# A change to a kernel

A Trainium2 kernel in raw Bass. Each change is traced through the code before it is run; then its result is given, and at the end why.

## The inputs

From the reference program:

~~~python
kernel_name = 'mk_hybrid_d1_jaxref_r8_ed8d17'
~~~

The reference program's inputs, by name, type and shape:

~~~text
L0_attn_a_hidden_states: float32 [2, 2048, 128]
L0_attn_a_Wq: float32 [1024, 128]
L0_attn_a_bq: float32 [1024]
L0_attn_a_Wk: float32 [1024, 128]
L0_attn_a_bk: float32 [1024]
L0_attn_a_Wv: float32 [1024, 128]
L0_attn_a_bv: float32 [1024]
L0_attn_a_Wo: float32 [128, 1024]
L0_attn_a_bo: float32 [128]
L0_attn_b_W: float32 [128, 384]
L0_ffn_w_router: float32 [128, 8]
L0_ffn_w1: float32 [8, 128, 512]
L0_ffn_b1: float32 [8, 512]
L0_ffn_w2: float32 [8, 512, 128]
L0_ffn_b2: float32 [8, 128]
~~~

## The kernel

This version passes the check below. Parts that the changes do not touch are left out, as marked.

~~~python
from contextlib import ExitStack
import concourse.bass as bass
from concourse import mybir
F32 = mybir.dt.float32
U32 = mybir.dt.uint32
I32 = mybir.dt.int32
F32R = mybir.dt.float32r
ALU = mybir.AluOpType
ACT = mybir.ActivationFunctionType
AX_X = mybir.AxisListType.X
P = 128
BATCH, SEQ, HID = 2, 2048, 128
TILES = BATCH * SEQ // P
SB_TILES = 4
SB = SB_TILES * P
NSB = TILES // SB_TILES
# ... lines 17 to 19 left out
CHUNKS = HEADS * HD // P
QBUF = 4
NEG = -1e30
EXPERTS, FFN, TOPK = 8, 512, 2
STEP = 8
HCHUNKS = FFN // P
# ... lines 26 to 34 left out
MASKED = 2.0 ** 53
BTILES = SEQ // P
START = 1
class Memory:
    def __init__(self, nc, ctx):
        self.nc, self.ctx = nc, ctx
    def sb(self, name, shape, dt=F32):
        return self.ctx.enter_context(self.nc.sbuf_tensor(name, shape, dt))
    def psum(self, name, shape, dt=F32):
        return self.ctx.enter_context(self.nc.psum_tensor(name, shape, dt))
    def sem(self, name):
        return self.ctx.enter_context(self.nc.semaphore(name))
class Chain:
    def __init__(self, eng, sem):
        self.eng, self.sem, self.base, self.n = eng, sem, 0, 0
    def enter(self, start, i, per):
        self.base, self.n = start + i * per, 0
    def mark(self, ins):
        self.n += 1
        return ins.then_inc(self.sem, 1)
    def wait(self):
        self.eng.wait_ge(self.sem, START + self.base + self.n)
    def link(self, ins):
        self.mark(ins)
        self.wait()
def stand_alone(eng, s):
    eng.sem_inc(s.s_passed, 1)
NORM = "chain var std xn tp"
ROUTE = NORM + " xs xc lg sh ex both cnt slot total"
EXPERT = "t xT xl w1 w2 h gelu y yb yo"
SIGNALS = {
    "norm0": NORM + " xT high",
# ... lines 67 to 73 stand in the diff
def window_constants(nc, pool, s):
    nc.gpsimd.memset(s.masks[:, :, :], 0.0).then_inc(s.s_mask, 1)
    pool.wait_ge(s.s_mask, 1)
    nc.gpsimd.affine_select(out=s.masks[:, :, 0:P], in_=s.masks[:, :, 0:P], compare_op=ALU.is_ge, fill=NEG,
                            base=0, pattern=[[0, SB_PER_BATCH], [1, P]], channel_multiplier=-1)
    nc.gpsimd.affine_select(out=s.masks[:, :, P:], in_=s.masks[:, :, P:], compare_op=ALU.is_ge, fill=NEG,
# ... lines 80 to 85 left out
    nc.gpsimd.memset(s.V[:, :, :, :, :], 1.0)
def fetch_outputs(sp, s, got):
    parts = s.yt.rearrange("(r t p) d -> r p t d", r=TOPK, p=P)
    for i in range(NSB):
# ... lines 90 to 92 left out
def combine(nc, ch, s, got, i, nth):
    r = slice(i * SB_TILES, (i + 1) * SB_TILES)
    ch.eng.wait_ge(s.fetched[i], 16 * TOPK * nth)
    for k in range(TOPK):
        ch.link(nc.vector.tensor_tensor(s.x[:, r, :], s.x[:, r, :], got[:, k, r, :], ALU.add))
def norm_stage(nc, sems, tag, s, first=False, collect=False):
    with ExitStack() as ctx:
# ... lines 100 to 105 left out
        S = s.signals[f"norm{tag}"]
# ... lines 107 to 114 left out
        if collect:
            @block.sync
            def _(sp):
                fetch_outputs(sp, s, got)
        @block.vector
        def _(dve):
            ch = Chain(dve, S["chain"])
            def statistics(i):
# ... lines 123 to 139 left out
                nc.vector.tensor_scalar(tmp[:, 5, r], tmp[:, 4, r], EPS, None, ALU.add).then_inc(S["var"], 1)
# ... lines 141 to 157 left out
        def _(act):
            if first:
                act.wait_ge(s.s_wqkvo, 64)
                for w, high in ((s.wq, s.wqh), (s.wk, s.wkh)):
                    nc.scalar.copy(high[:, :, :], w[:, :, :]).then_inc(S["high"], 1)
            for i in range(NSB + 1):
                if i < NSB:
                    act.wait_ge(S["var"], START + i + 1)
                    nc.scalar.activation(tmp[:, 0, tiles(i)], tmp[:, 5, tiles(i)], ACT.Sqrt).then_inc(S["std"], 1)
                if i > 0:
                    act.wait_ge(S["tp"], START + i)
                    nc.scalar.copy(s.xT[:, (i - 1) * SB:i * SB], tp[:, (i - 1) % 2, :]).then_inc(S["xT"], 1)
        @block.tensor
        def _(pe):
            pe.wait_ge(s.s_const, CONSTS)
            for i in range(NSB):
                pe.wait_ge(S["xn"], START + i + 1)
                if i >= 2:
                    pe.wait_ge(S["xT"], START + i - 1)
# ... lines 177 to 179 left out
        if first:
            @block.gpsimd
            def _(pool):
                window_constants(nc, pool, s)
                for n, (w, high, low) in enumerate(((s.wq, s.wqh, s.wql), (s.wk, s.wkh, s.wkl))):
                    pool.wait_ge(S["high"], START + n + 1)
# ... lines 186 to 193 stand in the diff
        self.put = [m.sem(f"r_put{tag}{k}") for k in range(bufs)]
        self.stats = sb("stats", [P, SB_TILES, 6])
        self.mean, self.rstd = (sb(n, [P, SB_TILES]) for n in ("mean", "rstd"))
        self.tmp = sb("tmp", [P, 6, SB_TILES])
        self.xs = sb("xs", [P, SB])
        self.xw = sb("xw", [P, bufs, TOPK, SB_TILES, ROW])
        self.sh, self.ex, self.pr, self.top, self.tf, self.both, self.place = (
            sb(n, small) for n in "sh ex pr top tf both place".split())
        self.ti = sb("ti", small, U32)
        self.red = sb("red", [P, 3, SB_TILES])
        self.hot, self.picked = (sb(n, [P, TOPK, SB_TILES, EXPERTS]) for n in ("hot", "picked"))
        self.acc = sb("acc", [P, SB_TILES + 1, EXPERTS])
        self.slotf = sb("slotf", [P, TOPK, SB_TILES])
        self.slot = sb("slot", [P, bufs, TOPK, SB_TILES], U32)
        self.few = sb("few", [P, 7, EXPERTS])
        self.fewi = sb("fewi", [P, 2, EXPERTS], I32)
    def buf(self, g):
        return g % self.bufs if isinstance(g, int) else 0
    def hold(self, eng, signal, value):
        eng.wait_ge(signal, value)
# ... lines 214 to 220 stand in the diff
        self.ch = Chain(dve, self.S["chain"])
        self.ch.enter(0, g, self.LINKS)
    def link(self, ins, alone=False):
        self.ch.link(ins)
        if alone and not isinstance(self.ch.base, int):
            stand_alone(self.ch.eng, self.s)
    def statistics(self, dve, g):
# ... lines 228 to 232 left out
        self.ch.mark(nc.vector.tensor_tensor(tmp[:, 0, :], me, mo, ALU.add))
        self.ch.mark(nc.vector.tensor_tensor(tmp[:, 1, :], me, mo, ALU.subtract))
        self.link(nc.vector.tensor_tensor(tmp[:, 2, :], ve, vo, ALU.add))
        self.ch.mark(nc.vector.tensor_scalar(self.mean[:, :], tmp[:, 0, :], 0.5, None, ALU.mult))
        self.link(nc.vector.scalar_tensor_tensor(tmp[:, 3, :], tmp[:, 1, :], 0.25, tmp[:, 1, :], ALU.mult, ALU.mult))
        self.link(nc.vector.scalar_tensor_tensor(tmp[:, 4, :], tmp[:, 2, :], 1.0 / HID, tmp[:, 3, :], ALU.mult, ALU.add))
        nc.vector.tensor_scalar(tmp[:, 5, :], tmp[:, 4, :], EPS, None, ALU.add).then_inc(self.S["var"], 1)
# ... lines 240 to 242 left out
    def normalise(self, dve, g):
# ... lines 244 to 248 left out
        for t in range(SB_TILES):
            ins = self.nc.vector.tensor_scalar(
                self.xw[:, self.buf(g), 0, t, 0:HID], self.tile(g, t),
# ... lines 252 to 258 left out
    def read(self, act, g, tp):
        act.wait_ge(self.S["tp"], START + g + 1)
        self.nc.scalar.copy(self.xs[:, :], tp).then_inc(self.S["xs"], 1)
# ... lines 262 to 267 left out
    def shift(self, dve, g, lg):
        self.hold(dve, self.S["lg"], START + g + 1)
        logits = lg.rearrange("p (t e) -> p t e", e=EXPERTS)
        self.link(self.nc.vector.tensor_reduce(self.red[:, 0, :], logits, AX_X, ALU.max))
        self.nc.vector.tensor_tensor(self.sh[:, :, :], logits, self.red[:, 0, :].unsqueeze(2).to_broadcast(
            [P, SB_TILES, EXPERTS]), ALU.subtract).then_inc(self.S["sh"], 1)
    def exponentials(self, act, g):
        act.wait_ge(self.S["sh"], START + g + 1)
        self.nc.scalar.activation(self.ex[:, :, :], self.sh[:, :, :], ACT.Exp).then_inc(self.S["ex"], 1)
    def order(self, dve, g):
        nc, red, wide = self.nc, self.red, [P, SB_TILES, EXPERTS]
        self.hold(dve, self.S["ex"], START + g + 1)
        self.link(nc.vector.tensor_reduce(red[:, 1, :], self.ex[:, :, :], AX_X, ALU.add))
        self.link(nc.vector.reciprocal(red[:, 2, :], red[:, 1, :]))
        self.link(nc.vector.tensor_tensor(self.pr[:, :, :], self.ex[:, :, :],
                                          red[:, 2, :].unsqueeze(2).to_broadcast(wide), ALU.mult), alone=True)
        for t in range(SB_TILES):
            ins = nc.vector.max(self.top[:, t, :], self.pr[:, t, :])
        self.link(ins, alone=True)
    def choose(self, dve, g):
        nc, wide, copy = self.nc, [P, SB_TILES, EXPERTS], self.nc.vector.tensor_copy
        for t in range(SB_TILES):
            ins = nc.vector.max_index(self.ti[:, t, :], self.top[:, t, :], self.pr[:, t, :])
# ... lines 291 to 297 stand in the diff
        self.link(nc.vector.tensor_tensor(self.hot[:, 1, :, :], self.s.iota[:, :].unsqueeze(1).to_broadcast(wide),
                                          self.tf[:, :, 1:2].to_broadcast(wide), ALU.is_equal))
        self.link(nc.vector.tensor_tensor(self.both[:, :, :], self.hot[:, 0, :, :], self.hot[:, 1, :, :], ALU.add))
    def accumulate(self, dve, g):
        for t in range(SB_TILES):
            self.link(self.nc.vector.tensor_tensor(self.acc[:, t + 1, :], self.acc[:, t, :], self.both[:, t, :], ALU.add))
        dve.sem_inc(self.S["both"], 1)
    def count(self, pe, g, cnt):
# ... lines 306 to 308 left out
        self.nc.tensor.matmul(cnt, self.s.ones[:, :], self.acc[:, 0:SB_TILES, :].rearrange("p t e -> p (t e)"),
                              start=False, stop=True).then_inc(self.S["cnt"], 1)
    def assign(self, dve, g, cnt):
        nc, wide = self.nc, [P, SB_TILES, EXPERTS]
        self.hold(dve, self.S["cnt"], START + g + 1)
        self.ch.mark(nc.vector.tensor_copy(self.acc[:, 0, :], self.acc[:, SB_TILES, :]))
        self.link(nc.vector.tensor_tensor(self.place[:, :, :], cnt.rearrange("p (t e) -> p t e", e=EXPERTS),
                                          self.s.base[:, :].unsqueeze(1).to_broadcast(wide), ALU.add))
    def slots(self, dve, g):
        nc = self.nc
        self.ch.mark(nc.vector.tensor_tensor(self.picked[:, 0, :, :], self.hot[:, 0, :, :], self.place[:, :, :], ALU.mult))
        self.link(nc.vector.tensor_tensor(self.picked[:, 1, :, :], self.hot[:, 1, :, :], self.place[:, :, :], ALU.mult))
        self.link(nc.vector.tensor_reduce(self.slotf[:, :, :], self.picked[:, :, :, :], AX_X, ALU.add))
        nc.vector.tensor_copy(self.slot[:, self.buf(g), :, :], self.slotf[:, :, :]).then_inc(self.S["slot"], 1)
# ... lines 323 to 329 left out
    def second(self, pool, g):
        self.hold(pool, self.S["xn"], START + g + 1)
        rows = self.xw[:, self.buf(g), :, :, :]
        self.nc.gpsimd.tensor_copy(rows[:, 1, :, 0:HID], rows[:, 0, :, 0:HID]).then_inc(self.S["xc"], 1)
    def scatter(self, pool, g, tiles):
        rows = self.s.xg[self.nth].rearrange("j p d -> (j p) d")
        self.hold(pool, self.S["xc"], START + g + 1)
        self.hold(pool, self.S["slot"], START + g + 1)
        for t in tiles:
            for r in range(TOPK):
                self.nc.gpsimd.indirect_dma_start(
                    out=rows, out_offset=bass.IndirectOffsetOnAxis(ap=self.slot[:, self.buf(g), r, t:t + 1], axis=0),
                    in_=self.xw[:, self.buf(g), r, t, :], in_offset=None).then_inc(self.put[self.buf(g)], 16)
    def scattered(self, pool):
        for put in self.put:
            pool.wait_ge(put, 16 * self.primed + 16 * TOPK * TILES // self.bufs)
    def sums(self, pe, total):
        self.nc.tensor.matmul(total, self.s.ones[:, :], self.acc[:, SB_TILES, :], start=True,
                              stop=True).then_inc(self.S["total"], 1)
    def table(self, dve, total, past, skip, emf):
        nc, s, few, fewi, copy = self.nc, self.s, self.few, self.fewi, self.nc.vector.tensor_copy
        ch = self.ch
# ... lines 352 to 373 left out
def tail_stage(nc, sems, s, rt):
    with ExitStack() as ctx:
# ... lines 376 to 382 left out
        S = rt.S
# ... lines 384 to 387 left out
        def _(sp):
            for to, of in s.late:
                sp.dma_start(to, of).then_inc(s.s_late, 16)
        @block.vector
        def _(dve):
# ... lines 393 to 407 left out
        def _(act):
# ... lines 409 to 412 left out
            for e in range(EXPERTS):
                nc.scalar.copy(s.w1h[:, e, :], s.w1[:, e, :]).then_inc(S["high"], 1)
        @block.tensor
        def _(pe):
# ... lines 417 to 421 left out
        def _(pool):
# ... lines 423 to 425 left out
def window_stage(nc, sems, s, rt):
    with ExitStack() as ctx:
# ... lines 428 to 431 left out
        K, V, masks, mask = s.K, s.V, s.masks, s.mask
# ... lines 433 to 435 left out
        pT = m.sb("pT", [P, 2, 2, 2, P])
# ... lines 437 to 442 left out
        ps = m.psum("ps", [P, 2, SB])
        pt = m.psum("pt", [P, 2, 2, 2, P])
        po = m.psum("po", [P, 2, SB])
        pout = m.psum("pout", [P, SB_TILES, P])
        S = s.signals["window"]
# ... lines 448 to 452 left out
        ROOT, TURN, LOGITS, EXPS, COUNT = (2, 2), (3, 2), (3, 3), (4, 0), (5, 2)
# ... lines 454 to 459 left out
        def _(pe):
# ... lines 461 to 480 left out
            def scores(c, b, u, G, first=False):
                if b == 0:
                    pe.wait_ge(S["q_rdy"], START + u + 1)
                    pe.wait_ge(S["k_rdy"], START + u + 1 + CHUNKS)
                for h in range(2):
                    if not first:
                        pe.wait_ge(S["max"], START + 2 * G - 1 + h)
                    r = slice(h * HD, (h + 1) * HD)
                    ins = nc.tensor.matmul(ps[:, h, 0:2 * P], Q[r, c % QBUF, b * P:(b + 1) * P],
                                           K[r, c, b * P:(b + 2) * P], start=True, stop=True)
                ins.then_inc(S["s"], 1)
            def transposes(b, G, first=False):
                pe.wait_ge(S["p"], START + 2 * G + 2)
                if not first:
                    pe.wait_ge(S["pt"], START + G - 1)
# ... lines 496 to 500 left out
            def values(c, b, u, G):
                pe.wait_ge(S["pt"], START + G + 1)
# ... lines 503 to 511 left out
                ins.then_inc(S["pv"], 1)
# ... lines 513 to 529 left out
            pe.sem_inc(S["r"], CHUNKS)
# ... lines 531 to 543 left out
            def turn(sb, routed):
                for c in range(CHUNKS):
                    u, v, vc, vsb = units(sb, c)
                    for b in range(SB_TILES):
                        G = SB_TILES * u + b
# ... lines 549 to 559 left out
                        if routed and (c, b) == TURN:
                            pe.wait_ge(S["pt"], START + G + 1)
# ... lines 562 to 584 left out
        def _(act):
            def probabilities(c, b, G):
                act.wait_ge(S["max"], START + 2 * G + 2)
                for h in range(2):
                    nc.scalar.activation(sc[:, b, h, :], sc[:, b, h, :], ACT.Exp, scale=-1.0,
                                         bias=mx[:, b, h:h + 1],
                                         accum_out=ls[:, c % 2, b, h:h + 1]).then_inc(S["p"], 1)
            def read_pt(b, G, first=False):
                act.wait_ge(S["t"], START + G + 1)
                if not first:
                    act.wait_ge(S["pv"], START + G - 1)
                nc.scalar.copy(pT[:, b % 2, :, :, :], pt[:, b % 2, :, :, :]).then_inc(S["pt"], 1)
            def read_q(v, c, v0=False):
# ... lines 598 to 600 left out
                nc.scalar.activation(lin[:, 0, :], pj[:, :], ACT.Identity, bias=s.bq[:, c:c + 1]).then_inc(S["q_sb"], 1)
            def read_k(v, c, v0=False):
# ... lines 603 to 605 left out
                nc.scalar.activation(lin[:, 1, :], pj[:, :], ACT.Identity, bias=s.bk[:, c:c + 1]).then_inc(S["k_sb"], 1)
            def high_x(sb):
                nc.scalar.copy(xh[:, bass.ds(sb % 2, 1), :].rearrange("p o t -> p (o t)"),
                               s.xT[:, bass.ts(sb % NSB, SB)]).then_inc(S["xh"], 1)
            def read_sums(u):
                act.wait_ge(S["r"], START + u + 1 + CHUNKS)
                act.wait_ge(S["norm"], START + u + 1)
                nc.scalar.copy(rT[:, :], pj[:, :]).then_inc(S["r_sb"], 1)
# ... lines 614 to 621 left out
            def turn(sb, routed):
                for c in range(CHUNKS):
                    u, v, vc, vsb = units(sb, c)
                    for b in range(SB_TILES):
                        G = SB_TILES * u + b
# ... lines 627 to 647 left out
        def _(dve):
            ch = Chain(dve, S["chain"])
            def maxima(c, b, G, first=False):
# ... lines 651 to 654 left out
                for h in range(2):
                    nc.vector.tensor_tensor_reduce(sc[:, b, h, :], ps[:, h, 0:2 * P],
                                                   (mask0 if b == 0 else mask)[:, :], -float(HD) ** -0.5, 3e38,
                                                   ALU.add, ALU.min, mx[:, b, h:h + 1]).then_inc(S["max"], 1)
# ... lines 659 to 665 left out
            def times_cos(sb, which):
                nc.vector.tensor_tensor(lin[:, which, :], lin[:, which, :], s.cos[:, pos(sb)], ALU.mult).then_inc(
                    S["q_cos" if which == 0 else "k_cos"], 1)
            def keep_v(v, c):
                dve.wait_ge(S["v_ps"], START + v + 1)
                dve.wait_ge(S["v_prev"], START + v + 1)
                nc.vector.tensor_tensor(V[:, c, 1:, :, :].rearrange("p t h d -> p t (h d)"),
                                        pj[:, :].rearrange("p (t d) -> p t d", t=SB_TILES),
                                        s.bv[:, c, :].unsqueeze(1).to_broadcast([P, SB_TILES, P]),
                                        ALU.add).then_inc(S["v_sb"], 1)
            def invert(u, c):
                dve.wait_ge(S["p"], START + 2 * SB_TILES * (u + 1))
                nc.vector.reciprocal(rs[:, c % 2, :, :], ls[:, c % 2, :, :]).then_inc(S["rs"], 1)
            def normalise(u, c):
                dve.wait_ge(S["pv"], START + SB_TILES * (u + 1))
                dve.wait_ge(S["out"], START + u + 1)
                dve.wait_ge(S["r_sb"], START + u + 1)
                nc.vector.tensor_tensor(oT[:, :], po[:, c % 2, :], rT[:, :], ALU.mult).then_inc(S["norm"], 1)
            def add_out(sb):
                dve.wait_ge(S["out"], START + CHUNKS * sb + 1)
                dve.wait_ge(S["xs"], START + sb + 1)
                own = s.padded[:, bass.ts(sb, SB_TILES), :]
                nc.vector.tensor_tensor(own, own, pout[:, :, :], ALU.add).then_inc(S["res"], 1)
# ... lines 689 to 691 left out
            dve.sem_inc(S["v_sb"], CHUNKS)
# ... lines 693 to 702 left out
            def turn(sb, routed):
# ... lines 704 to 706 left out
                for c in range(CHUNKS):
                    u, v, vc, vsb = units(sb, c)
                    for b in range(SB_TILES):
                        G = SB_TILES * u + b
# ... lines 711 to 753 left out
        def _(sp):
# ... lines 755 to 763 left out
        def _(pool):
            ch = Chain(pool, S["pool"])
            pool.sem_inc(S["k_rdy"], CHUNKS)
            def low_x(sb):
# ... lines 768 to 770 left out
                nc.gpsimd.tensor_tensor(half[1], s.xT[:, bass.ts(sb % NSB, SB)], half[0].bitcast(F32),
                                        ALU.subtract).then_inc(S["xl"], 1)
            pool.wait_ge(s.s_rope, 64)
            def take_x(sb):
                stand_alone(pool, s)
                nc.gpsimd.tensor_copy(xs[:, :], s.xT[:, bass.ts(sb % NSB, SB)]).then_inc(S["xs"], 1)
            def add_bias(sb):
                own = s.padded[:, bass.ts(sb + 1, SB_TILES), :]
                nc.gpsimd.tensor_tensor(own, own, s.bo[:, :].unsqueeze(1).to_broadcast([P, SB_TILES, HID]), ALU.add)
            take_x(0)
            def rotate(v, c, sb, which):
                pool.wait_ge(S["q_sh" if which == 0 else "k_sh"], START + v + 1)
                stand_alone(pool, s)
                nc.gpsimd.tensor_tensor(rot[:, which, :], rot[:, which, :], s.sin[:, pos(sb)], ALU.mult).then_inc(S["pool"], 1)
                ch.n += 1
                ch.wait()
# ... lines 787 to 790 left out
                nc.gpsimd.tensor_tensor(K[:, c, P:] if which else Q[:, c % QBUF, :], lin[:, which, :],
                                        rot[:, which, :], ALU.add).then_inc(S["k_rdy" if which else "q_rdy"], 1)
# ... lines 793 to 798 left out
            def unit(v, c, sb, spreads=False):
# ... lines 800 to 802 left out
                nc.gpsimd.tensor_copy(K[:, c, 0:P], K[:, c, SB:]).then_inc(S["k_prev"], 1)
                pool.wait_ge(S["v_sb"], START + v + CHUNKS)
                stand_alone(pool, s)
                nc.gpsimd.tensor_copy(V[:, c, 0, :, :], V[:, c, SB_TILES, :, :]).then_inc(S["v_prev"], 1)
# ... lines 807 to 839 left out
def expert_stage(nc, sems, tag, s):
    with ExitStack() as ctx:
# ... lines 842 to 852 left out
        py = m.psum(f"py{tag}", [P, 2, SB])
        S = s.signals[f"experts{tag}"]
# ... lines 855 to 878 left out
        def rows(dram, j):
            return dram[bass.ds(j, 1), :, :].rearrange("o (p r) d -> p (o r) d", r=GROUP // P)
        @block.sync
        def _(sp):
            def fetch(g, k):
                sp.dma_start(xt[:, k, :, :], rows(xg, g)).then_inc(load[k], 16)
# ... lines 885 to 896 left out
        def _(pool):
# ... lines 898 to 910 left out
        def _(pe):
# ... lines 912 to 948 left out
        def _(act):
            def read(j, k):
                act.wait_ge(S["t"], START + j + 1)
                nc.scalar.copy(xh[:, k % 2, :], px[:, 0:GROUP]).then_inc(S["xT"], 1)
            def gelu(j, k, e):
                act.wait_ge(S["h"], START + j + 1)
                for i in range(HCHUNKS):
                    nc.scalar.activation(hT[:, k % 2, i, :], ph[:, k % 2, i, :], ACT.Gelu_apprx_tanh,
                                         bias=s.b1[:, bass.ds(e * HCHUNKS + i, 1)]).then_inc(S["gelu"], 1)
# ... lines 958 to 972 left out
        def _(dve):
# ... lines 974 to 976 left out
            def low_x(j, k):
                dve.wait_ge(S["xT"], START + j + 1)
                nc.vector.tensor_tensor(xl[:, k % 2, :], px[:, 0:GROUP], xh[:, k % 2, :].bitcast(F32),
                                        ALU.subtract).then_inc(S["xl"], 1)
            def second_weights(j, k, e):
                nc.vector.tensor_copy(w2s[:, k % 2, :, :], s.w2[:, e, :, :]).then_inc(S["w2"], 1)
            def keep(j, k, e):
                dve.wait_ge(S["y"], START + j + 1)
                nc.vector.tensor_tensor(yo[:, k % YBUF, :, :], py[:, k % 2, 0:GROUP].rearrange("p (r d) -> p r d", d=P),
                                        s.b2[:, bass.ds(e, 1), :].to_broadcast([P, GROUP // P, HID]),
                                        ALU.add).then_inc(S["yb"], 1)
# ... lines 988 to 1011 left out
            low_x(1, 1)
            second_weights(0, 0, e0)
            steps(dve, body, 2, behind=True)
            dve.wait_ge(put[(GROUPS - 1 - YBUF) % STEP], 32 * (nth * ROUNDS + (GROUPS - 1 - YBUF) // STEP + 1))
            keep(GROUPS - 1, GROUPS - 1, expert(dve, GROUPS - 1))
# ... lines 1017 to 1025 stand in the diff
        U = m.sb("U", [P, UBUF, SB])
        tri = m.sb("tri", [P, P])
# ... lines 1028 to 1035 stand in the diff
        po = m.psum("bpo", [P, 2, SB])
        past, skip = (m.sb(x, [P, GROUPS, EXPERTS]) for x in ("bpast", "bskip"))
# ... lines 1038 to 1055 stand in the diff
        @block.tensor
        def _(pe):
            pe.wait_ge(s.s_late, 64)
            def route(b, g, now):
                for j in at(b, g, TURN):
                    rt.turn(pe, j, bank(now))
                for j in at(b, g, LOGITS):
                    rt.logits(pe, j, bank(now)[:, 0:few])
                for j in at(b, g, COUNT):
                    rt.count(pe, j, bank(now)[:, 0:few])
            def routed(b, g):
                for j in at(b, g - 1, TURN):
                    pe.wait_ge(rt.S["xs"], START + j + 1)
                for j in at(b, g - 1, LOGITS):
                    pe.wait_ge(rt.S["sh"], START + j + 1)
                for j in at(b, g - 1, COUNT):
# ... lines 1072 to 1104 stand in the diff
                    for t in range(n):
# ... lines 1106 to 1122 stand in the diff
                        pe.wait_ge(S["pt"], START + NCH * b + g)
                        route(b, g, g)
                    if g + AHEAD < NCH:
# ... lines 1126 to 1136 stand in the diff
                routed(1, g)
                if at(1, g, TURN) or at(1, g, LOGITS) or at(1, g, COUNT):
                    pe.wait_ge(S["pt"], START + END)
                route(1, g, now)
            rt.sums(pe, ps[:, 0, 0:EXPERTS])
        @block.scalar
        def _(act):
            def route(b, g):
                for j in at(b, g, ROOT):
                    rt.root(act, j)
                for j in at(b, g, EXPS):
                    rt.exponentials(act, j)
                for j in at(b, g, TURN):
# ... lines 1150 to 1156 stand in the diff
                    if a < 4:
                        ins = nc.scalar.copy(kT[:, sl], pp[:, a % 2, :])
                    else:
# ... lines 1160 to 1181 stand in the diff
                    nc.scalar.copy(pT[:, g % 2, 0:n, :], pt[:, g % 2, 0:n, :]).then_inc(S["pt"], 1)
                for g in range(AHEAD - 1):
                    copy(g)
                exponentials(0)
                for g in range(NCH):
                    if g + AHEAD - 1 < NCH:
                        copy(g + AHEAD - 1)
                    if g + 1 < NCH:
                        exponentials(g + 1)
                    read(g)
                    route(b, g)
            for g in range(NCH, NCH + MORE):
                route(1, g)
        @block.vector
# ... lines 1196 to 1202 stand in the diff
                for j in at(b, g, SLOTS):
                    rt.assign(dve, j, bank(g)[:, 0:few])
                    rt.slots(dve, j)
                for j in at(b, g, LOGITS):
                    rt.shift(dve, j, bank(g)[:, 0:few])
                for j in at(b, g, CHOOSE):
                    rt.order(dve, j)
                    rt.choose(dve, j)
                for j in at(b, g, SUM):
                    rt.accumulate(dve, j)
                for j in at(b, g, STATS):
                    ch.wait()
                    rt.statistics(dve, j)
                for j in at(b, g, NORMALISE):
                    rt.normalise(dve, j)
# ... lines 1218 to 1279 stand in the diff
        @block.gpsimd
        def _(pool):
            nc.gpsimd.memset(tri[:, :], 1.0).then_inc(S["tri"], 1)
# ... lines 1283 to 1292 stand in the diff
    pass
def bass_hybrid(nc, hidden, wq, wk, wv, wo, bq, bk, bv, bo, wb, w_router, w1, b1, w2, b2, cos, sin, out):
    with ExitStack() as ctx:
        m = Memory(nc, ctx)
        s = Shared()
        s.padded = m.sb("x", [P, SB_TILES + TILES, HID])
        s.x = s.padded[:, SB_TILES:, :]
        s.xT = m.sb("xT", [P, TILES * P])
        s.ids = m.sb("ids", [P, TOPK, TILES], U32)
# ... lines 1302 to 1305 left out
        s.before = m.sb("before", [P, P])
        s.xg = [nc.dram_tensor(f"xg{n}", [XBLOCKS, GROUP, ROW], F32, kind="Internal").ap() for n in range(2)]
# ... lines 1308 to 1313 left out
        s.ones = m.sb("ones", [P, P])
        s.iota = m.sb("iota", [P, EXPERTS])
        s.bq, s.bk = (m.sb(n, [P, CHUNKS]) for n in ("bq", "bk"))
        s.s_x = [m.sem(f"s_x{i}") for i in range(NSB // 2)]
# ... lines 1318 to 1322 left out
        s.fetched = [m.sem(f"got{i}") for i in range(NSB)]
        s.signals = {stage: {n: m.sem(f"{stage}_{n}") for n in names.split()} for stage, names in SIGNALS.items()}
# ... lines 1325 to 1328 left out
        rt = Router(nc, m, s, 1, 1, 1)
        with ExitStack() as actx:
# ... lines 1331 to 1336 left out
            s.V = a.sb("V", [P, CHUNKS, 1 + SB_TILES, 2, HD])
# ... lines 1338 to 1345 left out
            with nc.Block() as block:
                @block.sync
                def _(sp):
# ... lines 1349 to 1351 left out
                    for to, of in ((s.cos, cos), (s.sin, sin)):
                        sp.dma_start(to[:, :], of).then_inc(s.s_rope, 16)
# ... lines 1354 to 1358 left out
                def _(pe):
                    for of_stage in s.signals.values():
                        for signal in of_stage.values():
                            pe.sem_inc(signal, START)
                @block.scalar
                def _(act):
                    for to, of in ((s.wq, wq), (s.wk, wk), (s.wv, wv), (s.wo, wo)):
                        act.dma_start(to[:, :, :], of).then_inc(s.s_wqkvo, 16)
                    for to, of in small:
                        act.dma_start(to[:, :], of).then_inc(s.s_small, 16)
                @block.gpsimd
                def _(pool):
# ... lines 1371 to 1385 left out
                def _(dve):
# ... lines 1387 to 1407 left out
def last_stage(nc, sems, s, out, s_out):
    with ExitStack() as ctx:
        m = Memory(nc, ctx)
        got = m.sb("got", [P, TOPK, TILES, P])
        S = s.signals["last"]
# ... lines 1413 to 1415 left out
        def _(dve):
            ch = Chain(dve, S["chain"])
            for i in range(NSB):
                combine(nc, ch, s, got, i, 2)
                dve.sem_inc(S["sum"], 1)
        @block.sync
        def _(sp):
            fetch_outputs(sp, s, got)
            for i in range(NSB):
                sp.wait_ge(S["sum"], START + i + 1)
                r = slice(i * SB_TILES, (i + 1) * SB_TILES)
                sp.dma_start(tokens[:, r, :], s.x[:, r, :]).then_inc(s_out, 16)
            sp.wait_ge(s_out, 16 * NSB)
def kernel(**inputs):
# ... lines 1430 to 1436 left out
    rows = (_np.arange(CHUNKS)[:, None] * P + feature[None, :]).reshape(-1)
# ... lines 1438 to 1460 left out
~~~

## The check

Each version is built for the chip and then run in the instruction-level simulator with its race detector on. The run must end, and the outputs must be finite and agree with the reference within bounds. A version can fail by a data race, a semaphore race, a deadlock, NaN or inf, wrong values, a read of memory that it has not written, or a refusal by the build. The simulator fills memory that was never written with NaN and refuses most reads of bytes that still belong to an earlier tile. The race detector takes semaphore waits and drains, with what follows from them, as order. Queue order serves between TensorE's matmuls and transposes, except in the row-tile case below; on another engine it does not order a compute instruction's write after an earlier compute instruction's read, whatever the distance. It also counts as data races, when nothing orders them, two engines on one PSUM bank and 32-partition quadrant, reads included; two matmuls from different row tiles of one tiling mode into one bank and quadrant; and two Pool instructions in which different Q7 cores both read or both write the same 16 partitions, the cores being counted from each operand's start partition. A wait on an engine's compute instruction covers its earlier compute instructions. Most reads of SBUF or PSUM bytes last written under another tensor's name are refused, padding included.

## Change 1, to the kernel above

~~~diff
--- before.py
+++ after.py
@@ -67,7 +67,7 @@
     "window": "xs xh xl q_ps k_ps v_ps q_sb k_sb v_sb q_sh k_sh q_cos k_cos q_rdy k_rdy "
               "k_prev v_prev s max p t pt pv rs rb r r_sb norm out res chain pool",
     "norm1": ROUTE + " high", "experts1": EXPERT,
-    "norm2": NORM + " xT", "full": "proj qk v s copy u bias p w0 t pt pv pre pre_sb o chain tri",
+    "norm2": NORM + " xT", "full": "proj qk v s copy u bias p w0 t pt pv pre flag o chain tri",
     "norm3": ROUTE, "experts3": EXPERT,
     "last": "chain sum",
 }
@@ -186,8 +186,9 @@
                     nc.gpsimd.tensor_tensor(low[:, :, :], w[:, :, :], high[:, :, :].bitcast(F32), ALU.subtract)
 class Router:
     LINKS = 30
-    def __init__(self, nc, m, s, tag, bufs, primed):
+    def __init__(self, nc, m, s, tag, bufs, primed, where=lambda g: g):
         self.nc, self.s, self.S, self.nth, self.bufs, self.primed = nc, s, s.signals[f"norm{tag}"], tag // 2, bufs, primed
+        self.where = where
         small = [P, SB_TILES, EXPERTS]
         def sb(name, shape, dt=F32):
             return m.sb(f"r{tag}_{name}", shape, dt)
@@ -214,7 +215,7 @@
         if not isinstance(value, int):
             stand_alone(eng, self.s)
     def tile(self, g, t):
-        return self.s.x[:, bass.ds(g * SB_TILES + t, 1), :].rearrange("p o d -> p (o d)")
+        return self.s.x[:, bass.ds(self.where(g) * SB_TILES + t, 1), :].rearrange("p o d -> p (o d)")
     def start(self, dve):
         self.ch = Chain(dve, self.S["chain"])
     def begin(self, dve, g):
@@ -291,7 +292,7 @@
         self.ch.mark(ins)
         for k in range(TOPK):
             self.ch.mark(copy(self.xw[:, self.buf(g), k, :, HID + 1], self.top[:, :, k]))
-        self.link(copy(self.xw[:, self.buf(g), :, :, HID].bitcast(U32), self.s.ids[:, :, bass.ts(g, SB_TILES)]))
+        self.link(copy(self.xw[:, self.buf(g), :, :, HID].bitcast(U32), self.s.ids[:, :, bass.ts(self.where(g), SB_TILES)]))
         self.link(copy(self.tf[:, :, :], self.ti[:, :, :]))
         self.ch.mark(nc.vector.tensor_tensor(self.hot[:, 0, :, :], self.s.iota[:, :].unsqueeze(1).to_broadcast(wide),
                                              self.tf[:, :, 0:1].to_broadcast(wide), ALU.is_equal))
@@ -1017,9 +1018,10 @@
 def full_stage(nc, sems, s):
     AHEAD = 7
     UBUF = AHEAD + 3
+    FBUF = 3
     with ExitStack() as ctx:
         m = Memory(nc, ctx)
-        rt = Router(nc, m, s, 3, 2, 0)
+        rt = Router(nc, m, s, 3, 2, 0, lambda j: BTILES // SB_TILES * (j // 4) + 3 - j % 4)
         qT = m.sb("qT", [P, SEQ])
         kT = m.sb("kT", [P, SEQ])
         V = m.sb("bV", [P, BTILES, HID + 1])
@@ -1028,8 +1030,9 @@
         mn = m.sb("mn", [P, UBUF, BTILES // 4])
         st = m.sb("st", [P, UBUF, 4])
         pT = m.sb("bpT", [P, 2, 4, P])
-        pre = m.sb("pre", [P, HID + 1])
-        oo = m.sb("oo", [P, HID + 1])
+        pre = m.sb("pre", [P, BTILES, HID + 1])
+        flag = m.sb("flag", [P, FBUF, SB])
+        oo = m.sb("oo", [P, 2, HID + 1])
         pp = m.psum("pp", [P, 2, SB])
         ps = m.psum("bps", [P, 2, SB])
         pt = m.psum("bpt", [P, 2, 4, P])
@@ -1038,18 +1041,19 @@
         emf = m.sb("bemf", [P, 3, GROUPS])
         S = s.signals["full"]
         block = ctx.enter_context(nc.Block())
-        chunks = [[(k, min(4, BTILES - k)) for k in range(i, BTILES, 4)] for i in range(BTILES)]
-        first = [sum(len(c) for c in chunks[:i]) for i in range(BTILES + 1)]
+        rows = [(BTILES - 1 - r, [(k, min(4, BTILES - k)) for k in range(BTILES - 1 - r, BTILES, 4)])
+                for r in range(BTILES)]
+        first = [sum(len(chunks) for _, chunks in rows[:r]) for r in range(BTILES + 1)]
         NCH = first[-1]
-        MARKS = 4 * BTILES + NCH
-        chunk = [(i, c, k0, n) for i in range(BTILES) for c, (k0, n) in enumerate(chunks[i])]
+        MARKS = 2 * BTILES + BTILES - 1 + sum(len(chunks) > 1 for _, chunks in rows)
+        chunk = [(r, i, c, k0, n) for r, (i, chunks) in enumerate(rows) for c, (k0, n) in enumerate(chunks)]
         def at(b, g, step):
             now = NCH * b + g
             return [j for j in range(NSB) if ROUTE_AT[j] + step == now]
         ROUTE_AT = [first[4 * j % BTILES + 4] + 1 + NCH * (j // 4) for j in range(NSB)]
-        ROUTE_AT[3], ROUTE_AT[7] = NCH + 5, 2 * NCH + 2
-        END, MORE = 2 * NCH, 9
-        STATS, ROOT, NORMALISE, TURN, LOGITS, EXPS, CHOOSE, SUM, COUNT, SLOTS = 0, 0, 1, 2, 3, 3, 4, 5, 6, 6
+        ROUTE_AT[3], ROUTE_AT[4], ROUTE_AT[5], ROUTE_AT[7] = NCH + 3, NCH + 10, NCH + 17, 2 * NCH + 1
+        END, MORE = 2 * NCH, 12
+        STATS, ROOT, NORMALISE, TURN, LOGITS, EXPS, CHOOSE, SUM, COUNT, SLOTS, SCATTER = 0, 0, 1, 2, 3, 3, 4, 5, 6, 6, 7
         few = SB_TILES * EXPERTS
         def bank(g):
             return pt[:, (g - 1) % 2, :, :].rearrange("p a b -> p (a b)")
@@ -1072,33 +1076,41 @@
                     pe.wait_ge(rt.S["slot"], START + j + 1)
             for b in range(BATCH):
                 xs = s.xT[:, b * SEQ:(b + 1) * SEQ]
-                for a in range(12):
+                def scores(g):
+                    r, i, c, k0, n = chunk[g]
+                    if g >= 2:
+                        pe.wait_ge(S["copy"], START + NCH * b + g - 1)
+                    nc.tensor.matmul(ps[:, g % 2, 0:n * P], qT[:, i * P:(i + 1) * P], kT[:, k0 * P:(k0 + n) * P],
+                                     start=True, stop=True).then_inc(S["s"], 1)
+                for a in range(16):
                     if a >= 2:
-                        k = min(a - 1, 8)
-                        pe.wait_ge(S["qk"], START + 8 * b + k)
-                        if a - 1 > 8:
-                            pe.wait_ge(S["v"], START + 4 * b + a - 9)
+                        pe.wait_ge(S["qk"], START + 8 * b + min(a - 1, 8))
+                    if 10 <= a < 14:
+                        pe.wait_ge(S["v"], START + 4 * b + a - 9)
+                    if a >= 14:
+                        pe.wait_ge(S["pre"], START + 4 * b + a - 13)
                     if a < 2:
-                        pe.wait_ge(S["pre_sb"], START + (BTILES - 1) * b)
+                        pe.wait_ge(S["pre"], START + 4 * b)
+                    if a == 12:
+                        pe.wait_ge(S["v"], START + 4 * (b + 1))
+                        for g in range(AHEAD):
+                            scores(g)
                     sl = slice(a % 4 * SB, (a % 4 + 1) * SB)
                     if a < 8:
                         w = s.wb[:, HID:2 * HID] if a < 4 else s.wb[:, 0:HID]
                         ins = nc.tensor.matmul(pp[:, a % 2, :], w, xs[:, sl], start=True, stop=True)
+                    elif a >= 12:
+                        g = a % 4 * SB_TILES
+                        ins = nc.tensor.matmul(pp[:, a % 2, :], s.ones[:, :], V[:, g:g + SB_TILES, 0:HID],
+                                               start=True, stop=True)
                     else:
                         for t in range(SB_TILES):
                             g = a % 4 * SB_TILES + t
                             ins = nc.tensor.matmul(pp[:, a % 2, t * P:(t + 1) * P], xs[:, g * P:(g + 1) * P],
                                                    s.wb[:, 2 * HID:], start=True, stop=True)
                     ins.then_inc(S["proj"], 1)
-                pe.wait_ge(S["qk"], START + 8 * (b + 1))
-                def scores(g):
-                    i, c, k0, n = chunk[g]
-                    if g >= 2:
-                        pe.wait_ge(S["copy"], START + NCH * b + g - 1)
-                    nc.tensor.matmul(ps[:, g % 2, 0:n * P], qT[:, i * P:(i + 1) * P], kT[:, k0 * P:(k0 + n) * P],
-                                     start=True, stop=True).then_inc(S["s"], 1)
                 def turn(g):
-                    i, c, k0, n = chunk[g]
+                    r, i, c, k0, n = chunk[g]
                     pe.wait_ge(S["p"], START + NCH * b + g + 1)
                     pe.wait_ge(S["pt"], START + NCH * b + max(g - 1, 0))
                     routed(b, g)
@@ -1106,17 +1118,14 @@
                         ins = nc.tensor.transpose(pt[:, g % 2, t, :], U[:, g % UBUF, t * P:(t + 1) * P], s.ident[:, :])
                     ins.then_inc(S["t"], 1)
                 def values(g):
-                    i, c, k0, n = chunk[g]
+                    r, i, c, k0, n = chunk[g]
                     pe.wait_ge(S["pt"], START + NCH * b + g + 1)
                     if c == 0:
-                        pe.wait_ge(S["o"], START + BTILES * b + max(i - 1, 0))
+                        pe.wait_ge(S["o"], START + BTILES * b + max(r - 1, 0))
                     for t in range(n):
-                        ins = nc.tensor.matmul(po[:, i % 2, 0:HID + 1], pT[:, g % 2, t, :], V[:, k0 + t, :],
+                        ins = nc.tensor.matmul(po[:, r % 2, 0:HID + 1], pT[:, g % 2, t, :], V[:, k0 + t, :],
                                                start=(c == 0 and t == 0), stop=(k0 + t == BTILES - 1))
                     ins.then_inc(S["pv"], 1)
-                for g in range(AHEAD):
-                    scores(g)
-                pe.wait_ge(S["v"], START + 4 * (b + 1))
                 for g in range(NCH):
                     turn(g)
                     if at(b, g, TURN) or at(b, g, LOGITS) or at(b, g, COUNT):
@@ -1126,11 +1135,6 @@
                         scores(g + AHEAD)
                     if g > 0:
                         values(g - 1)
-                    i, c, _, _ = chunk[g]
-                    if c == 0 and i > 0:
-                        pe.wait_ge(S["pre_sb"], START + (BTILES - 1) * b + max(i - 2, 0))
-                        nc.tensor.matmul(pp[:, i % 2, 0:HID + 1], s.ones[:, :], V[:, i - 1, :], start=True,
-                                         stop=True).then_inc(S["pre"], 1)
                 values(NCH - 1)
             for now in range(NCH, NCH + MORE):
                 g = now
@@ -1150,7 +1154,7 @@
                     rt.read(act, j, bank(g))
             for b in range(BATCH):
                 for a in range(8):
-                    act.wait_ge(S["proj"], START + 12 * b + a + 1)
+                    act.wait_ge(S["proj"], START + 16 * b + a + 1)
                     if a == 0:
                         act.wait_ge(S["pv"], START + NCH * b)
                     sl = slice(a % 4 * SB, (a % 4 + 1) * SB)
@@ -1160,22 +1164,22 @@
                         ins = nc.scalar.mul(qT[:, sl], pp[:, a % 2, :], float(HID) ** -0.5 / MASKED)
                     ins.then_inc(S["qk"], 1)
                 def copy(g):
-                    i, c, k0, n = chunk[g]
+                    r, i, c, k0, n = chunk[g]
                     act.wait_ge(S["s"], START + NCH * b + g + 1)
                     if g >= UBUF:
                         act.wait_ge(S["t"], START + NCH * b + g - UBUF + 1)
                     nc.scalar.copy(U[:, g % UBUF, 0:n * P], ps[:, g % 2, 0:n * P]).then_inc(S["copy"], 1)
                 def exponentials(g):
-                    i, c, k0, n = chunk[g]
-                    bias = st[:, i % UBUF, 1:2]
+                    r, i, c, k0, n = chunk[g]
+                    bias = st[:, r % UBUF, 1:2]
                     if c == 0:
-                        act.wait_ge(S["bias"], START + BTILES * b + i + 1)
-                        nc.scalar.activation(st[:, i % UBUF, 2:3], s.ones[:, 0:1], ACT.Exp, scale=-MASKED,
+                        act.wait_ge(S["bias"], START + BTILES * b + r + 1)
+                        nc.scalar.activation(st[:, r % UBUF, 2:3], s.ones[:, 0:1], ACT.Exp, scale=-MASKED,
                                              bias=bias).then_inc(S["w0"], 1)
                     sl = U[:, g % UBUF, 0:n * P]
-                    nc.scalar.activation(sl, sl, ACT.Exp, scale=-MASKED, bias=bias).then_inc(S["p"], 1)
+                    nc.scalar.activation(sl, sl, ACT.Exp, scale=MASKED, bias=bias).then_inc(S["p"], 1)
                 def read(g):
-                    n = chunk[g][3]
+                    n = chunk[g][4]
                     act.wait_ge(S["t"], START + NCH * b + g + 1)
                     if g >= 2:
                         act.wait_ge(S["pv"], START + NCH * b + g - 1)
@@ -1196,7 +1200,9 @@
         def _(dve):
             ch = Chain(dve, S["chain"])
             nc.vector.memset(V[:, :, HID:], 1.0)
-            dve.wait_ge(S["tri"], START + 2)
+            nc.vector.memset(pre[:, 0, :], 0.0)
+            for i in range(1, BTILES):
+                nc.vector.memset(pre[:, i, HID:], float(i * P))
             rt.start(dve)
             rt.link(nc.vector.memset(rt.acc[:, 0, :], 0.0))
             def route(b, g):
@@ -1218,62 +1224,60 @@
             for b in range(BATCH):
                 ch.enter(0, b, MARKS)
                 for a in range(8, 12):
-                    dve.wait_ge(S["proj"], START + 12 * b + a + 1)
+                    dve.wait_ge(S["proj"], START + 16 * b + a + 1)
                     if a == 8:
                         dve.wait_ge(S["pv"], START + NCH * b)
-                        dve.wait_ge(S["pre"], START + (BTILES - 1) * b)
                     g = a % 4 * SB_TILES
                     nc.vector.tensor_copy(V[:, g:g + SB_TILES, 0:HID],
                                           pp[:, a % 2, :].rearrange("p (t d) -> p t d", t=SB_TILES)).then_inc(S["v"], 1)
+                def sums(a):
+                    dve.wait_ge(S["proj"], START + 16 * b + a + 1)
+                    for t in range(SB_TILES):
+                        i = a % 4 * SB_TILES + t
+                        if i < BTILES - 1:
+                            ins = nc.vector.tensor_tensor(pre[:, i + 1, 0:HID], pre[:, i, 0:HID],
+                                                          pp[:, a % 2, t * P:(t + 1) * P], ALU.add)
+                            ch.link(ins)
+                    dve.sem_inc(S["pre"], 1)
                 def take(g):
-                    i, c, k0, n = chunk[g]
-                    if c == 0 and i >= UBUF:
-                        dve.wait_ge(S["p"], START + NCH * b + first[i - UBUF + 1])
-                    dve.wait_ge(S["copy"], START + NCH * b + g + 1)
+                    r, i, c, k0, n = chunk[g]
+                    if c == 0 and r >= UBUF:
+                        dve.wait_ge(S["p"], START + NCH * b + first[r - UBUF + 1])
+                    dve.wait_ge(S["flag"], START + NCH * b + g + 1)
                     to = U[:, g % UBUF, 0:n * P]
-                    if c == 0:
-                        ch.link(nc.vector.tensor_tensor(to[:, 0:P], to[:, 0:P], tri[:, :], ALU.mult))
-                    nc.vector.scalar_tensor_tensor(to, to, 0.0, to, ALU.is_equal, ALU.subtract).then_inc(S["u"], 1)
-                    dve.wait_ge(S["u"], START + NCH * b + g + 1)
-                    ch.mark(nc.vector.tensor_reduce(mn[:, i % UBUF, c:c + 1], to, AX_X, ALU.min))
-                    if c == len(chunks[i]) - 1:
-                        ch.wait()
-                        ch.link(nc.vector.tensor_reduce(st[:, i % UBUF, 0:1], mn[:, i % UBUF, 0:c + 1], AX_X, ALU.min))
-                        nc.vector.tensor_scalar(st[:, i % UBUF, 1:2], st[:, i % UBUF, 0:1], MASKED, None,
-                                                ALU.mult).then_inc(S["bias"], 1)
-                def finish(i):
-                    if i > 0:
-                        dve.wait_ge(S["pre"], START + (BTILES - 1) * b + i)
-                        if i == 1:
-                            nc.vector.tensor_copy(pre[:, :], pp[:, i % 2, 0:HID + 1]).then_inc(S["pre_sb"], 1)
-                        else:
-                            nc.vector.tensor_tensor(pre[:, :], pre[:, :], pp[:, i % 2, 0:HID + 1],
-                                                    ALU.add).then_inc(S["pre_sb"], 1)
-                        dve.wait_ge(S["pre_sb"], START + (BTILES - 1) * b + i)
-                    dve.wait_ge(S["pv"], START + NCH * b + first[i + 1])
-                    if i > 0:
-                        dve.wait_ge(S["w0"], START + BTILES * b + i + 1)
-                        ins = nc.vector.scalar_tensor_tensor(oo[:, :], pre[:, :], st[:, i % UBUF, 2:3],
-                                                             po[:, i % 2, 0:HID + 1], ALU.mult, ALU.add)
-                    else:
-                        ins = nc.vector.tensor_copy(oo[:, :], po[:, 0, 0:HID + 1])
-                    ins.then_inc(S["o"], 1)
-                    dve.wait_ge(S["o"], START + BTILES * b + i + 1)
-                    ch.link(nc.vector.reciprocal(st[:, i % UBUF, 3:4], oo[:, HID:]))
+                    top = mn[:, r % UBUF, c:c + 1]
+                    nc.vector.tensor_tensor_reduce(to, to, flag[:, g % FBUF, 0:n * P], 1.0, -3e38, ALU.subtract, ALU.max,
+                                                   top).then_inc(S["u"], 1)
+                    if c == len(rows[r][1]) - 1:
+                        dve.wait_ge(S["u"], START + NCH * b + g + 1)
+                        if c > 0:
+                            top = st[:, r % UBUF, 0:1]
+                            ch.link(nc.vector.tensor_reduce(top, mn[:, r % UBUF, 0:c + 1], AX_X, ALU.max))
+                        nc.vector.tensor_scalar(st[:, r % UBUF, 1:2], top, -MASKED, None, ALU.mult).then_inc(S["bias"], 1)
+                def finish(r):
+                    i = rows[r][0]
+                    dve.wait_ge(S["pv"], START + NCH * b + first[r + 1])
+                    dve.wait_ge(S["w0"], START + BTILES * b + r + 1)
+                    nc.vector.scalar_tensor_tensor(oo[:, r % 2, :], pre[:, i, :], st[:, r % UBUF, 2:3],
+                                                   po[:, r % 2, 0:HID + 1], ALU.mult, ALU.add).then_inc(S["o"], 1)
+                    dve.wait_ge(S["o"], START + BTILES * b + r + 1)
+                    ch.link(nc.vector.reciprocal(st[:, r % UBUF, 3:4], oo[:, r % 2, HID:]))
                     own = s.x[:, b * BTILES + i, :]
-                    ch.mark(nc.vector.scalar_tensor_tensor(own, oo[:, 0:HID], st[:, i % UBUF, 3:4], own,
+                    ch.mark(nc.vector.scalar_tensor_tensor(own, oo[:, r % 2, 0:HID], st[:, r % UBUF, 3:4], own,
                                                            ALU.mult, ALU.add))
                 for g in range(AHEAD - 1):
                     take(g)
+                for a in range(12, 16):
+                    sums(a)
                 for g in range(NCH):
                     if g + AHEAD - 1 < NCH:
                         take(g + AHEAD - 1)
                     if g >= 2 and chunk[g - 2][0] != chunk[g - 1][0]:
                         finish(chunk[g - 2][0])
                     route(b, g)
-                for i in range(chunk[NCH - 2][0], BTILES):
-                    finish(i)
-                assert ch.n == MARKS
+                for r in range(chunk[NCH - 2][0], BTILES):
+                    finish(r)
+                assert ch.n == MARKS, ch.n
             for g in range(NCH, NCH + MORE):
                 route(1, g)
             rt.table(dve, ps[:, 0, 0:EXPERTS], past, skip, emf)
@@ -1283,10 +1287,32 @@
             pool.wait_ge(S["tri"], START + 1)
             nc.gpsimd.affine_select(out=tri[:, :], in_=tri[:, :], compare_op=ALU.is_ge, fill=0.0, base=0,
                                     pattern=[[1, P]], channel_multiplier=-1).then_inc(S["tri"], 1)
+            pool.wait_ge(S["tri"], START + 2)
             pool.wait_ge(s.s_zeroed2, 16 * ZERO_DMAS)
-            for j in range(NSB):
-                rt.second(pool, j)
-                rt.scatter(pool, j, range(SB_TILES))
+            def route(b, g):
+                for t in range(SB_TILES):
+                    for j in at(b, g, SCATTER + t):
+                        rt.scatter(pool, j, (t,))
+                for j in at(b, g, TURN):
+                    rt.second(pool, j)
+            for b in range(BATCH):
+                def mark(g):
+                    r, i, c, k0, n = chunk[g]
+                    pool.wait_ge(S["copy"], START + NCH * b + g + 1)
+                    of = U[:, g % UBUF, 0:n * P]
+                    if c == 0:
+                        nc.gpsimd.tensor_tensor(of[:, 0:P], of[:, 0:P], tri[:, :], ALU.mult).then_inc(S["tri"], 1)
+                        pool.wait_ge(S["tri"], START + 2 + BTILES * b + r + 1)
+                    pool.wait_ge(S["u"], START + NCH * b + max(g + 1 - FBUF, 0))
+                    nc.gpsimd.tensor_scalar(flag[:, g % FBUF, 0:n * P], of, 0.0, None, ALU.is_equal).then_inc(S["flag"], 1)
+                for g in range(AHEAD - 1):
+                    mark(g)
+                for g in range(NCH):
+                    if g + AHEAD - 1 < NCH:
+                        mark(g + AHEAD - 1)
+                    route(b, g)
+            for g in range(NCH, NCH + MORE):
+                route(1, g)
             rt.scattered(pool)
 CONSTS = 2
 class Shared:
~~~

### Trace

1. The hunks, in order.
 - SIGNALS: `pre_sb` becomes `flag`; the semaphore count is unchanged.
 - Router: a `where` map is used in `tile` and in the `ids` column.
 - full_stage buffers: `FBUF = 3`; `pre` grows to [P,16,129], `flag` [P,3,512] is new, `oo` has two slots. PSUM stays at pp, ps, pt, po, two banks each.
 - Rows run in reverse (`rows`, `first`, `MARKS`, `ROUTE_AT`, `MORE`, `SCATTER`).
 - PE: 16 projection steps with column sums of V at a = 12..15; the early scores move to a == 12; the `pre` matmuls are dropped from the loop.
 - ACT: proj stride 16, rows keyed by r, exp scale +MASKED.
 - DVE: memsets of `pre`, plus `sums`, a fused `take` and a new `finish`; the `tri` wait is dropped.
 - Pool: `mark` does the tri multiply and the zero flags; second/scatter are interleaved.

2. Counts. Rows r = 0..3 (i = 15..12) have 1 chunk, 4..7 have 2, 8..11 have 3 and 12..15 have 4. So first[4]=4, first[8]=12, first[12]=24, NCH=40. Chain marks per batch are 15 links in `sums` (i = 0..14), 12 reduces for rows with c > 0, and 2 per `finish` = 32, so 59. MARKS = 32+15+12 = 59, and the assertion holds.

3. Arithmetic. Before: u = (x==0) − x, min, exp(−M·u + M·min). Now: `ALU.subtract, ALU.max` gives x − flag and its maximum, bias = −M·max, exp(M·u + bias). A masked entry is −1, as its negation was +1 before. w0 = exp(−M + bias) is unchanged in meaning. With scale 1.0 it does not matter where the scale enters. The values agree.

4. Prefix sums. The `ones` matmul over V[:, g:g+4, 0:HID] puts 4×128 = 512 fp32 in one bank, each tile's column sum on every partition. `pre[i+1] = pre[i] + sum(tile i)` follows, and column HID is memset to i·128. `sums` writes only 0:HID, so the counts survive into batch 1. For i = 0 the row is zero from `memset(pre[:, 0, :], 0.0)`. Is that memset ordered before the first read? `rt.link(nc.vector.memset(rt.acc...))` follows it on DVE and waits, which covers the earlier memsets. The output operand is 2-D and the moving operand 3-D, each 512 elements. The Trainium skill does not say that a builder compares ranks; both are legal patterns.

5. pp banks. a=8 waits qk 7, and a=9 waits qk 8. a=10,11 wait v 1,2. a=12 waits v 4, and a=13 waits v 4. a=14 needs pre 1: `sums(12)` links every read of pp[0] before `sem_inc`. a=15 needs pre 2. In batch 1, a<2 waits `START + 4`, after sums(15), whose last tile is skipped but whose other three are waited. No PE/DVE bank overlap is left.

6. Scores at a == 12. qT and kT are complete by the qk 8 wait. Scores 0..6 need copies up to 4; ACT does copies 0..5 before `exponentials(0)`. DVE does take(0..5) before sums(12), needing flags 1..6 and so scores 0..5, all issued before a=12's matmul. PE blocks at a=14 only until sums(12). There is no cycle.

7. Flag slots. mark(g) writes slot g%3, last read by take(g−3). The wait is u ≥ g−2, which is exactly that take. In batch 1, g=0 waits u ≥ START+40, covering all older readers; slot 1's last user was 37. For c == 0, the multiply is followed by `pool.wait_ge(S["tri"], START + 2 + BTILES*b + r + 1)`: r=0 gives START+3 after two setup increments, and b=1,r=0 gives START+19 after 18+1. These are exact. Pool operands all start at partition 0, so the same cores meet the same partitions, and no operand is in PSUM.

8. U slots. copy(g≥10) waits t of g−10, which follows p, bias, u and flag. That covers Pool's reads as well as DVE's writes. Across batches ACT waits pv 40. ACT's in-place exp waits `bias` of the row, issued after u for the row's last chunk.

9. mn and st reuse. For rows 0..3, `top` is mn itself, read by an unwaited-on tensor_scalar. Could take at r=10 overwrite it while it is read? `wait_ge(S["p"], ... first[r-UBUF+1])` gives p ≥ 1 at r=10; ACT's p came after waiting bias, which that tensor_scalar incremented. That closes it. st column 2: ACT rewrites it at r+10 after a bias that DVE incremented after finish(r)'s `o` wait (finish(0) at loop 2, take(20) at loop 14).

10. oo and po. oo[r%2] is read by the residual op of r with only a mark. finish(r+1)'s link waits a chain count that includes it, before finish(r+2) writes the slot. po[r%2] waits o ≥ r−1, so row r−2 was read; batch 1 rows 0 and 1 wait START+16. pre of batch 0 is read under `o` waits before batch 1 writes it.

11. Progress in the loop at g. DVE take(g+6) needs mark(g+6), which needs copy(g+6), which needs scores(g+6), issued at PE loop g−1. Mark waits u ≥ g+4, reached by take(g+3). exponentials(g+1) needs at most take(g+4), from DVE loop g−2. finish at loop g wants pv g−1, given in PE loop g−1. values(g−1) on one-chunk rows waits o ≥ g−2, given by finish(g−3) at DVE loop g−1. All point backwards.

12. Routing times: 5, 13, 25, 43, 50, 57, 65, 81. where = 3,2,1,0,7,6,5,4, matching rows finished: finish(3) at g=5, finish(7) at 13, finish(11) at 25, row 15 before batch 1. Batch 1 gives 45, 53, 65, 80 against 50, 57, 65, 81. `ch.wait()` at STATS covers the residual write. Gaps are at least 7, so steps 0..6 do not overlap between groups. The last scatter is 81+10 = 91 = 40+51, inside MORE = 12.

13. Scatter. Slot is ready at +6 and scatter runs at +7..+10; `second` runs at +2 after xn at +1. Buffer reuse: j=5 normalises at 58, j=3's scatters end at 53; j=6 at 66 against j=4's 60. Pool never waits on a DVE step that waits on a later Pool step. The put waits in `normalise` are left out, so their exact counts cannot be read, but their per-buffer totals do not change: 8·4·16 = 512 per buffer. PE's router bank is guarded by `routed` at the next g, as the +2, +3, +6 steps are unchanged.

14. Space. Growth is 7740 + 6144 + 516 = 14400 bytes per partition. The total cannot be formed, since several allocations are left out; the printed ones suggest room below about 208 KiB. V in batch 1 is rewritten after pv 40, which comes after the V-sum matmuls on PE.

15. Weighing: no fault was found. The riskiest new access is Pool's `flag` and U traffic beside DVE, closed by the u wait at `max(g + 1 - FBUF, 0)` and the flag wait in `take`. What remains is space and unseen lines. The forecast is a pass.

Verdict before the run: it passes the check (chance of passing: 83 in 100).

### Result

The version passed the check. It also gave the right result on a Trainium2 chip.

## Why change 1 passed

A near version failed with a data race:

~~~text
RaceCondition: Single-core race (core 0)
WRITE(oo) without proper synchronization with prior op READ(oo) which is DVE instruction #2554, but this WRITE is only synchronized with DVE instructions through #2553.
Prior Instruction I-11456 : DVE TensorScalarPtr wait:S[full_chain]>=22 out=[dt.float32@x_set+2304:[[4608, 128], [1, 128]]] in=[dt.float32@oo_set:[[129, 128], [1, 128]], dt.float32@st_set+7:[[40, 128], [1, 1]], dt.float32@x_set+2304:[[4608, 128], [1, 128]]] op0=AluOpType.mult reverse0=False op1=AluOpType.add reverse1=False apply_transpose=False is_tensor_scalar_addr=False is_scalar_tensor_tensor=True is_tensor_tensor_scan=False negate_second_output=False  update:S[full_chain]++1
[cut]
~~~

From that version to this one:

~~~diff
--- before.py
+++ after.py
@@ -1033,5 +1033,5 @@
         pre = m.sb("pre", [P, BTILES, HID + 1])
         flag = m.sb("flag", [P, FBUF, SB])
-        oo = m.sb("oo", [P, HID + 1])
+        oo = m.sb("oo", [P, 2, HID + 1])
         pp = m.psum("pp", [P, 2, SB])
         ps = m.psum("bps", [P, 2, SB])
@@ -1259,10 +1259,10 @@
                     dve.wait_ge(S["pv"], START + NCH * b + first[r + 1])
                     dve.wait_ge(S["w0"], START + BTILES * b + r + 1)
-                    nc.vector.scalar_tensor_tensor(oo[:, :], pre[:, i, :], st[:, r % UBUF, 2:3],
+                    nc.vector.scalar_tensor_tensor(oo[:, r % 2, :], pre[:, i, :], st[:, r % UBUF, 2:3],
                                                    po[:, r % 2, 0:HID + 1], ALU.mult, ALU.add).then_inc(S["o"], 1)
                     dve.wait_ge(S["o"], START + BTILES * b + r + 1)
-                    ch.link(nc.vector.reciprocal(st[:, r % UBUF, 3:4], oo[:, HID:]))
+                    ch.link(nc.vector.reciprocal(st[:, r % UBUF, 3:4], oo[:, r % 2, HID:]))
                     own = s.x[:, b * BTILES + i, :]
-                    ch.mark(nc.vector.scalar_tensor_tensor(own, oo[:, 0:HID], st[:, r % UBUF, 3:4], own,
+                    ch.mark(nc.vector.scalar_tensor_tensor(own, oo[:, r % 2, 0:HID], st[:, r % UBUF, 3:4], own,
                                                            ALU.mult, ALU.add))
                 for g in range(AHEAD - 1):
~~~

The place that could most easily break is `oo` in `finish`. The residual op reads it under `ch.mark` only, and the next row's `scalar_tensor_tensor` writes it. The rule is the checker's: on DVE, queue order does not order a write after an earlier read.

The old kernel had one `oo` too. `dve.wait_ge(S["pre_sb"], ...)` stood before its next write, on an instruction issued after the residual, and so covered that read. This change removes that wait.

With one slot, the near version raced. The message's read is at `x_set+2304`; 2304/128 = 18, less 4 padding tiles gives i = 14, so r = 1. Its wait of 22 is START plus 21: 15 links in `sums`, three `take` links (chunks 5, 7 and 9 end rows of two chunks), finish(0)'s link and mark, and finish(1)'s reciprocal, as 15+3+2+1 = 21. The next write of `oo` in the code is finish(2)'s; only take(10) stands between, the first of its row's two chunks, with neither a link nor a wait on `u`. Finish(1) itself was saved by take(9)'s link.

In this version `oo[:, r % 2, :]` alternates. Slot r%2 is rewritten in finish(r+2), after `ch.link(nc.vector.reciprocal(...))` in finish(r+1), whose chain count includes row r's residual.

The trace in hindsight. The forecast was right. Step 10 decided it: finish(r+1)'s link waits a count that includes row r's residual before finish(r+2) writes the slot. The final weighing named `flag` and U as riskiest, while the near run failed on `oo`, which step 10 had closed. Step 13 rested on left-out put waits in `normalise`, and step 14 on left-out allocations; the pass settles both for the simulator, and the chip run gave the right result.

To carry over. When a change removes a same-engine wait from a repeated DVE stage, list every buffer that the wait also protected against a rewrite after a read, and check that a later wait or an explicit drain, or a second slot whose rewrite comes behind one, covers each one on iterations where no other link intervenes.
